# A change to a kernel

A Trainium2 kernel in raw Bass. Each change is traced through the code before it is run; then its result is given, and at the end why.

## The inputs

The reference program's inputs, by name, type and shape:

~~~text
dense_ctx: float32 [2048, 16]
ids: int32 [2048, 39]
tbl_0: float32 [1250, 16]
tbl_1: float32 [1250, 16]
tbl_2: float32 [125000, 16]
tbl_3: float32 [125000, 16]
tbl_4: float32 [12500, 16]
tbl_5: float32 [125000, 16]
tbl_6: float32 [125000, 16]
tbl_7: float32 [125000, 16]
tbl_8: float32 [1250, 16]
tbl_9: float32 [12500, 16]
tbl_10: float32 [12500, 16]
tbl_11: float32 [12500, 16]
tbl_12: float32 [12500, 16]
tbl_13: float32 [12500, 16]
tbl_14: float32 [1000, 16]
tbl_15: float32 [1000, 16]
tbl_16: float32 [125000, 16]
tbl_17: float32 [12500, 16]
tbl_18: float32 [1000, 16]
tbl_19: float32 [1000, 16]
tbl_20: float32 [1250, 16]
tbl_21: float32 [12500, 16]
tbl_22: float32 [1250, 16]
tbl_23: float32 [12500, 16]
tbl_24: float32 [12500, 16]
tbl_25: float32 [1250, 16]
tbl_26: float32 [125000, 16]
tbl_27: float32 [125000, 16]
tbl_28: float32 [1250, 16]
tbl_29: float32 [1250, 16]
tbl_30: float32 [12500, 16]
tbl_31: float32 [12500, 16]
tbl_32: float32 [12500, 16]
tbl_33: float32 [125000, 16]
tbl_34: float32 [125000, 16]
tbl_35: float32 [1250, 16]
tbl_36: float32 [125000, 16]
tbl_37: float32 [1250, 16]
tbl_38: float32 [1250, 16]
W_top1: float32 [272, 512]
b_top1: float32 [512]
W_top2: float32 [512, 256]
b_top2: float32 [256]
W_top3: float32 [256, 1]
L0_rec_w0: float32 [39, 39, 128]
L0_rec_w1: float32 [39, 64, 128]
L0_rec_w2: float32 [39, 64, 128]
L0_rec_b0: float32 [128]
L0_rec_b1: float32 [128]
L0_rec_b2: float32 [128]
~~~

## The kernel

This version passes the check below. Lines that stand in the diff are not repeated here, as marked.

~~~python
import concourse.bass as bass
from concourse import mybir
from contextlib import ExitStack
F32 = mybir.dt.float32
F32R = mybir.dt.float32r
I32 = mybir.dt.int32
ALU = mybir.AluOpType
ACT = mybir.ActivationFunctionType
BATCH, NF, D, S, K1 = 2048, 39, 16, 128, 64
DENSE, H1, H2 = 16, 512, 256
TB = 128
TILES = BATCH // TB
DC = 4
CPT = D // DC
N = DC * TB
R2 = 2 * NF
NO = 3
R0 = NO * NF
T0 = 7
LAST0 = 2 * NF
T1 = 20
# ... lines 22 to 33 stand in the diff
SPL = sorted(SPLIT)
PLAIN = [k for k in range(STEPS) if k not in SPLIT]
NS, NS_PRE = len(SPL), sum(L1B <= k < L2 for k in SPL)
# ... lines 37 to 44 stand in the diff
    return NS_PRE + NS * c + sum(s <= k for s in SPL) - (NS_PRE if end and k >= L2 else 0)
def group_no(c, layer, skipped=0):
# ... lines 47 to 53 stand in the diff
        def sb(name, shape, dt=F32):
            return ctx.enter_context(nc.sbuf_tensor(name, shape, dt))
        def pb(name, shape):
            return ctx.enter_context(nc.psum_tensor(name, shape, F32))
        def sem(name):
            return ctx.enter_context(nc.semaphore(name))
        ids_sb = sb("ids_sb", [TB, TILES, NF], I32)
        idx = sb("idx", [TB, NF], I32)
# ... lines 62 to 69 stand in the diff
        xk2 = sb("xk2", [128, N])
        P = sb("P", [128, RING, 2, N])
        Ph = sb("Ph", [128, RING, 2, N], F32R)
        Pl = sb("Pl", [128, RING, 2, N], F32R)
        w0 = sb("w0", [R0, T0, S])
        wp = sb("wp", [128, len(PLAIN), 2, S])
        wh = sb("wh", [128, NS, 2, S], F32R)
        wl = sb("wl", [128, NS, 2, S], F32R)
        bias = sb("bias", [S, 3])
        direct = sb("direct", [128, 3, DC, TB])
        half = sb("half", [128, 2, TB])
        feat = sb("feat", [128, 2, BATCH])
        ident = sb("ident", [128, 128])
        wt3 = sb("wt3", [128, H2 // 128])
        bt1 = sb("bt1", [128, H1 // 128])
        bt2 = sb("bt2", [128, H2 // 128])
        xflat = xb[:, :, :, :].rearrange("p q j n -> p (q j n)")
        at = [0]
# ... lines 88 to 94 stand in the diff
        wt1 = xt[:, 0:2, :]
        wt1d = xt[0:DENSE, 2, :]
        wt2 = xt[:, 3:5, :].rearrange("p a (b n) -> p (a b) n", n=H2)
        h1 = xt[:, 8:16, :].rearrange("p (u m) n -> p u m n", u=2)
# ... lines 99 to 108 stand in the diff
        weights_made = sem("weights_made")
        incident = sem("incident")
        idx_ready = sem("idx_ready")
        gathered = sem("gathered")
        high_done = sem("high_done")
        emb2_ready = sem("emb2_ready")
# ... lines 115 to 122 stand in the diff
        steps_done = sem("steps_done")
        squares_done = sem("squares_done")
        xk1_ready = sem("xk1_ready")
        xk2_ready = sem("xk2_ready")
        z_read = sem("z_read")
        folds = sem("folds")
        dense_in = sem("dense_in")
        mlp_in = sem("mlp_in")
        m1_ready = sem("m1_ready")
        m1_read = sem("m1_read")
        m2_ready = sem("m2_ready")
        m2_read = sem("m2_read")
        m3_ready = sem("m3_ready")
        m3_read = sem("m3_read")
        out_done = sem("out_done")
        block = ctx.enter_context(nc.Block())
        def dram_pair(k):
            if k >= L2:
# ... lines 141 to 158 stand in the diff
            sp.dma_start(wt2, wt2_d.rearrange("(t p) n -> p t n", p=128)).then_inc(mlp_in, 16)
            sp.wait_ge(products, CREDIT + all_steps - (PAIRS - PRE - 2))
            sp.dma_start(dense, dense_d).then_inc(dense_in, 16)
            sp.wait_ge(m3_read, BATCH // N)
            sp.dma_start(out.rearrange("(a n) o -> a (n o)", a=1), y_sb).then_inc(out_done, 16)
            sp.wait_ge(out_done, 16)
        @block.gpsimd
        def _(pool):
            for layer in range(3):
                pool.memset(direct[:, layer], 0.0).then_inc(folds, 3)
            pool.memset(ident[:, :], 0.0).then_inc(idx_ready, 1)
            pool.wait_ge(idx_ready, 1)
            pool.affine_select(out=ident[:, :], in_=ident[:, :], compare_op=ALU.not_equal, fill=1.0, base=0,
                               pattern=[[-1, 128]], channel_multiplier=1).then_inc(idx_ready, 1)
            pool.wait_ge(ids_in, 16)
            def settle():
                pool.sem_inc(settled, 1)
            def pick_ids(T):
                settle()
                pool.tensor_copy(idx[:, :], ids_sb[:, bass.ds(T, 1), :].rearrange("p a f -> p (a f)"))\
                    .then_inc(idx_ready, 1)
                pool.wait_ge(idx_ready, T + 3)
                settle()
            def gather(f):
                pool.indirect_dma_start(emb[:, f, :], None, tables[f],
                                        bass.IndirectOffsetOnAxis(ap=idx[:, f:f + 1], axis=0)).then_inc(gathered, 16)
            def split_emb(T):
                pool.wait_ge(gathered, (T + 1) * (16 * NF))
                settle()
                src = emb[:, :, :].rearrange("p f d -> p d f")
                pool.tensor_copy(emb2[:, :, 0, :].bitcast(F32R), src).then_inc(high_done, 1)
                pool.wait_ge(high_done, T + 1)
                pool.tensor_tensor(emb2[:, :, 1, :].bitcast(F32R), src, emb2[:, :, 0, :], ALU.subtract)\
                    .then_inc(emb2_ready, 1)
            def fold(n, layer, T, q):
                rows, col = {0: (slice(0, K1), 0), 1: (slice(K1, S), 0), 2: (slice(0, S), 1)}[layer]
                pool.wait_ge(z_read, Z_CREDIT + n + 1)
                r = direct[rows, layer]
                h = half[rows]
                f = feat[rows, col, bass.ds(T * TB, TB)]
                pool.tensor_tensor(h, r[:, 0:2], r[:, 2:4], ALU.add).then_inc(folds, 1)
                pool.wait_ge(folds, FOLD_CREDIT + 3 * n + 1)
                settle()
                if q == 0:
                    pool.tensor_tensor(f, h[:, 0], h[:, 1], ALU.add).then_inc(folds, 2)
                else:
                    pool.tensor_tensor(f, f, h[:, 0], ALU.add).then_inc(folds, 1)
                    pool.wait_ge(folds, FOLD_CREDIT + 3 * n + 2)
                    settle()
                    pool.tensor_tensor(f, f, h[:, 1], ALU.add).then_inc(folds, 1)
                pool.wait_ge(folds, FOLD_CREDIT + 3 * n + 3)
                settle()
            pick_ids(0)
            for f in range(NF):
                gather(f)
            split_emb(0)
            for g in range(2):
                fold(g, 0, 0, g)
            def tile(T, first=False, last=False):
                if not last:
                    pool.wait_ge(emb2_ready, T + 1)
                    pick_ids(T + 1)
                G = T * PER["group"] + 1
                for c in range(CPT):
                    skipped = int(last and c == CPT - 1)
                    if not (first and c == 0):
                        fold(G + group_no(c, 2, skipped), 2, T - (c == 0), (c - 1) % CPT)
                    if not last and c < 2:
                        for f in range(20 * c, min(20 * c + 20, NF)):
                            gather(f)
                        pool.wait_ge(gathered, 16 * (NF * (T + 1) + min(20 * c + 20, NF)))
                    fold(G + group_no(c, 1, skipped), 1, T, c)
                    if not last and c == 1:
                        pool.wait_ge(aux_ready, T * PER["aux"] + AUX * (c + 2) + 1)
                        split_emb(T + 1)
                    if not (last and c >= 2):
                        fold(G + group_no(c, 0), 0, T + (c + 2) // CPT, (c + 2) % CPT)
            tile(0, first=True)
            with pool.Fori(1, TILES - 1) as T:
                tile(T)
            tile(TILES - 1, last=True)
            fold(TILES * PER["group"] - 1, 2, TILES - 1, CPT - 1)
        @block.scalar
# ... lines 242 to 260 stand in the diff
            def relu(layer, chunk, n, before, z):
                lo, hi = slice(0, K1), slice(K1, S)
                b = bias[:, layer:layer + 1]
                if layer < 2:
                    xk, ready = ((xk1[:, chunk % 2], xk1_ready), (xk2, xk2_ready))[layer]
                    act.activation(xk[lo, :], z[lo], ACT.Relu, bias=b[lo])
                    act.activation(xk[hi, :], z[lo], ACT.Relu, bias=b[lo]).then_inc(ready, 1)
                rows_in = slice(0, S) if layer == 2 else hi
                rows_out = (lo, hi, slice(0, S))[layer]
# ... lines 270 to 287 stand in the diff
                G = T * PER["group"] + 1
                for c in range(CPT):
                    end = last and c == CPT - 1
# ... lines 291 to 313 stand in the diff
                            relu(2, c - 1, n, None if first and c == 1 else n - 3 + skipped, z_ps[:, (c - 1) % 2])
                        if k == RELU1_AT:
                            act.wait_ge(steps_done, T * PER["step"] + step_no(c, L1B - 1) + 1)
                            n = G + group_no(c, 1, skipped)
                            relu(1, c, n, None if first and c == 0 else n - 3 + skipped, z_ps[:, c % 2])
                        if k in SPLIT and not (end and L1B <= k < L2):
                            round_(T, step_no(c, k, end))
                        if k == RELU0_AT and not no0:
                            act.wait_ge(squares_done, T * CPT + c + 3)
                            n = G + group_no(c, 0)
                            relu(0, c + 2, n, n - (2 if first and c == 0 else 3), z0_ps)
            tile(0, first=True)
            with act.Fori(1, TILES - 1) as T:
                tile(T)
            tile(TILES - 1, last=True)
            act.wait_ge(steps_done, all_steps)
            n = TILES * PER["group"] - 1
            relu(2, CPT - 1, n, n - 2, z_ps[:, (CPT - 1) % 2])
            for s in range(BATCH // N + 2):
                if s < BATCH // N:
                    for m in range(H1 // 128):
# ... lines 335 to 352 stand in the diff
            dve.wait_ge(weights_in, 16 * n_loads)
# ... lines 354 to 364 stand in the diff
                    .then_inc(products, 1)
            def low(T, s, count):
                dve.wait_ge(rounded, T * PER["split"] + count)
                dve.tensor_tensor(Pl[:, s % RING], P[:, s % RING], Ph[:, s % RING], ALU.subtract)\
# ... lines 369 to 375 stand in the diff
            if L2 - 1 in SPLIT:
                low(0, PRE - 1, NS_PRE)
            def tile(T, last=False):
                for c in range(CPT):
                    end = last and c == CPT - 1
                    waiting = None
                    for k in range(STEPS):
                        if end and L1B <= k < L2:
                            if waiting:
                                low(T, *waiting)
                                waiting = None
                            continue
                        s = step_no(c, k, end)
                        if k == L1B:
                            dve.wait_ge(xk1_ready, T * CPT + c + 2)
# ... lines 391 to 397 stand in the diff
                        elif k < L2:
                            product(T, s, x_slot(c + 1, k - L1B), xk1[:, (c + 1) % 2])
                        else:
                            product(T, s, x_slot(c, k - L2), xk2[:, :])
                        if waiting:
                            low(T, *waiting)
                        waiting = (s, splits_to(c, k, end)) if k in SPLIT else None
                    if waiting:
                        low(T, *waiting)
            with dve.Fori(0, TILES - 1) as T:
                tile(T)
# ... lines 409 to 432 stand in the diff
                    for j in range(2):
                        m = pe.matmul(z, wp[:, PLAIN.index(k), j, :], P[:, s % RING, j, :], start=start and j == 0,
                                      stop=stop and j == 1)
                else:
                    q = SPL.index(k)
                    pe.wait_ge(rounded, T * PER["split"] + count)
                    for j in range(2):
                        for i, w in enumerate((wh, wl)):
                            pe.matmul(z, w[:, q, j, :], Ph[:, s % RING, j, :], start=start and i + j == 0, stop=False)
                    pe.wait_ge(low_ready, T * PER["split"] + count)
                    for j in range(2):
                        m = pe.matmul(z, wh[:, q, j, :], Pl[:, s % RING, j, :], start=False, stop=stop and j == 1)
                m.then_inc(steps_done, 1)
# ... lines 446 to 480 stand in the diff
                    end = last and c == CPT - 1
                    no0 = last and c >= 2
# ... lines 483 to 515 stand in the diff
                            pe.wait_ge(z_read, Z_CREDIT + G + group_no(c, 2) + 1)
                        if k == L2:
                            pe.wait_ge(z_read, Z_CREDIT + G + group_no(c, 1, skipped) + 1)
                        contract(T, step_no(c, k, end), k, splits_to(c, k, end),
                                 z_ps[:, (c + 1) % 2, :] if L1B <= k < L2 else z, k in (L1B, L2), k in (L1B - 1, STEPS - 1))
            tile(0, first=True)
            with pe.Fori(1, TILES - 1) as T:
                tile(T)
            tile(TILES - 1, last=True)
            groups = TILES * PER["group"]
            pe.wait_ge(z_read, Z_CREDIT + groups)
            pe.wait_ge(folds, FOLD_CREDIT + 3 * groups)
            pe.wait_ge(mlp_in, 3 * 16)
            for s in range(BATCH // N + 2):
                if s < BATCH // N:
                    cols = slice(s * N, (s + 1) * N)
# ... lines 532 to 538 stand in the diff
                            pe.wait_ge(dense_in, 16)
                        pe.matmul(o_, wt1d[:, m * 128:(m + 1) * 128], dense[:, cols], start=False, stop=True)\
                            .then_inc(m1_ready, 1)
                if 1 <= s <= BATCH // N:
                    pe.wait_ge(m1_read, 4 * s)
                    for m in range(H2 // 128):
# ... lines 545 to 551 stand in the diff
                    pe.wait_ge(m2_read, 2 * (s - 1))
# ... lines 553 to 559 stand in the diff
    import numpy as np
    import concourse.bacc as bacc
# ... lines 562 to 570 stand in the diff
    for t in range(T0):
        for r in range(NO):
            offset = NO * t + r
            if offset > NF // 2:
                continue
            j = (i + offset) % NF
            sel0[:, i, t, r, i] = 1
            sel0[:, j, t, r, i] = 1
            w0a[r, :, t] = w[i, j]
            if offset:
# ... lines 581 to 596 stand in the diff
        "dense": np.ascontiguousarray(a["dense_ctx"].T),
        "wt1": a["W_top1"], "bt1": np.ascontiguousarray(a["b_top1"].reshape(H1 // 128, 128).T),
        "wt2": a["W_top2"], "bt2": np.ascontiguousarray(a["b_top2"].reshape(H2 // 128, 128).T),
        "wt3": np.ascontiguousarray(a["W_top3"].reshape(H2 // 128, 128).T),
    }
    names = list(arrays)
    for f in range(NF):
        arrays[f"tbl_{f}"] = a[f"tbl_{f}"]
    nc = bacc.Bacc("TRN2", target_bir_lowering=False, num_devices=1)
# ... lines 606 to 610 stand in the diff
~~~

## The check

Each version is built for the chip and then run in the instruction-level simulator with its race detector on. The run must end, and the outputs must be finite and agree with the reference within bounds. A version can fail by a data race, a semaphore race, a deadlock, NaN or inf, wrong values, a read of memory that it has not written, or a refusal by the build. The simulator fills memory that was never written with NaN and refuses most reads of bytes that still belong to an earlier tile.

## Change 1, to the kernel above

~~~diff
--- before.py
+++ after.py
@@ -22,12 +22,11 @@
 PAIRS = T1 // 2
 PRE = 4
 L1B, L2, STEPS = PAIRS - PRE, PAIRS, 2 * PAIRS
-SPLIT = {0, 1, 2, 4, 5, 6, 7, 8, 10, 11, 12, 13, 15, 16, 17, 18}
-SEL_AHEAD, COPY_AHEAD = 6, 4
-assert SEL_AHEAD - 2 == PRE == COPY_AHEAD
+SPLIT = {0, 2, 4, 5, 7, 8, 10, 11, 13, 14, 16, 17, 18}
 RING = 4
 XSLOTS = PAIRS + PRE
-TRANSPOSE_AT, X2_AT = 0, 2
+TRANSPOSE_AT, X2_AT = 0, 1
+ROWS_AT, ROWS_COPY_AT = 2, 3
 SUM_AT = [3, 5, 7, 9, 11, 12, 14]
 SQUARE_LAG, CONTRACT_LAG = 2, 3
 RELU2_AT, RELU1_AT, RELU0_AT = 3, 9, 19
@@ -37,8 +36,9 @@
 CREDIT = 2
 FOLD_CREDIT = 9
 Z_CREDIT = 1
-AUX = 1 + T0
-PER = dict(step=STEPS * CPT, split=NS * CPT, group=3 * CPT, sel=PAIRS * CPT, aux=AUX * CPT)
+AUX = 2 + T0
+SCRATCH = 4
+PER = dict(step=STEPS * CPT, split=NS * CPT, group=3 * CPT, aux=AUX * CPT)
 def step_no(c, k, end=False):
     return PRE + STEPS * c + k - (PRE if end and k >= L2 else 0)
 def splits_to(c, k, end=False):
@@ -47,7 +47,9 @@
     return 3 * c + {2: 0, 1: 1, 0: 2}[layer] - skipped
 def x_slot(chunk, p):
     return PRE * (chunk % 2) + p if p < PRE else PRE + p
-def build(nc, ids, tables, sel0_d, sel1_d, inc_d, w0a_d, w0b_d, w1_d, w2_d, b_d, dense_d, wt1_d, bt1_d, wt2_d, bt2_d,
+def fills(T, c, p):
+    return 2 * T + c // 2 + 1 if p < PRE else CPT * T + c + 1
+def build(nc, ids, tables, x0_dram, sel0_d, inc_d, w0a_d, w0b_d, w1_d, w2_d, b_d, dense_d, wt1_d, bt1_d, wt2_d, bt2_d,
           wt3_d, out):
     ctx = ExitStack()
     with ctx:
@@ -62,8 +64,8 @@
         emb = sb("emb", [TB, NF, D])
         emb2 = sb("emb2", [TB, D, 2, NF])
         x2 = sb("x2", [R2, 2, N], F32R)
-        sel0 = sb("sel0", [R2, T0, R0], F32R)
-        sel1 = sb("sel1", [R2, T1, 128], F32R)
+        sel0 = sb("sel0", [R2, T0 + 1, R0], F32R)
+        rows_sb = sb("rows_sb", [NF, 2, N])
         sq = sb("sq", [R0, 2, N])
         xb = sb("xb", [128, XSLOTS, 2, N])
         xk1 = sb("xk1", [128, 2, N])
@@ -88,7 +90,7 @@
         def stage(rows, a, b):
             at[0] += a * b
             return xflat[0:rows, at[0] - a * b:at[0]].rearrange("p (a b) -> p a b", b=b)
-        sel0_st, sel1_st, inc = stage(R2, T0, R0), stage(R2, T1, 128), stage(R0, T0, NF)
+        sel0_st, inc = stage(R2, T0 + 1, R0), stage(R0, T0, NF)
         w0a_st, w0b_st = stage(R0, T0, S), stage(R0, T0, S)
         w_st = stage(128, NS, 2 * S).rearrange("p q (j m) -> p q j m", j=2)
         xt = xb[:, :, :, :].rearrange("p q j n -> p (q j) n")
@@ -99,10 +101,11 @@
         dense = xt[0:DENSE, 16:20, :].rearrange("p t n -> p (t n)")
         h2 = xt[:, 20:24, :].rearrange("p (u m) n -> p u m n", u=2)
         y_sb = xt[0:1, 24:28, :].rearrange("p t n -> p (t n)")
-        xb_ps = pb("xb_ps", [128, 2, 2, N])
-        z_ps = pb("z_ps", [128, 2, N])
-        z0_ps = pb("z0_ps", [128, N])
-        aux_ps = pb("aux_ps", [128, N])
+        ps = pb("ps", [128, 8, N])
+        z_ps = ps[:, 0:2, :]
+        z0_ps = ps[:, 2, :]
+        aux_ps = ps[:, 3:5, :]
+        m1_ps, m2_ps, m3_ps = ps[:, 4:8, :], ps[:, 0:2, :], ps[:, 3, :]
         ids_in = sem("ids_in")
         weights_in = sem("weights_in")
         parts_made = sem("parts_made")
@@ -115,8 +118,9 @@
         settled = sem("settled")
         aux_ready = sem("aux_ready")
         aux_read = sem("aux_read")
-        sel_ready = sem("sel_ready")
-        xb_copied = sem("xb_copied")
+        rows_written = sem("rows_written")
+        rows_settled = sem("rows_settled")
+        xb_in = [sem(f"xb_in_{q}") for q in range(XSLOTS)]
         products = sem("products")
         rounded = sem("rounded")
         low_ready = sem("low_ready")
@@ -141,18 +145,51 @@
                 return w2_d[:, 2 * (k - L2):2 * (k - L2) + 2, :]
             p = (k + PRE) % PAIRS
             return w1_d[:, 2 * p:2 * p + 2, :]
-        n_loads = 9 + STEPS
+        n_loads = 8 + STEPS
         all_steps = TILES * PER["step"]
         @block.sync
         def _(sp):
             sp.dma_start(ids_sb[:, :, :], ids.rearrange("(t p) f -> p t f", p=TB)).then_inc(ids_in, 16)
-            for dst, src in ((w0a_st, w0a_d), (w0b_st, w0b_d), (inc, inc_d), (sel0_st, sel0_d), (sel1_st, sel1_d),
+            for dst, src in ((w0a_st, w0a_d), (w0b_st, w0b_d), (inc, inc_d), (sel0_st, sel0_d),
                              (bias[:, :], b_d), (wt3[:, :], wt3_d), (bt1[:, :], bt1_d), (bt2[:, :], bt2_d)):
                 sp.dma_start(dst, src).then_inc(weights_in, 16)
             for q, k in enumerate(SPL):
                 sp.dma_start(w_st[:, q], dram_pair(k)).then_inc(weights_in, 16)
             for q, k in enumerate(PLAIN):
                 sp.dma_start(wp[:, q], dram_pair(k)).then_inc(weights_in, 16)
+            def write_rows(T, c):
+                sp.wait_ge(aux_read, T * PER["aux"] + AUX * c + 2)
+                sp.dma_start(x0_dram[c % SCRATCH, 0:NF, :], rows_sb[:, c % 2, :]).then_inc(rows_written, 16)
+                sp.wait_ge(rows_written, 16 * (T * CPT + c + 1))
+                sp.sem_inc(rows_settled, 1)
+            def spread(c, p):
+                q = x_slot(c, p)
+                for j in range(2):
+                    h = 4 * p + j
+                    src = x0_dram[c % SCRATCH, h:h + 3:2, :] if h + 2 < NF else x0_dram[c % SCRATCH, h:h + 1, :]
+                    n = src.shape[0]
+                    sp.dma_start(xb[j * K1:(j + 1) * K1, q, 0:n, :], src.unsqueeze(0).broadcast_to([K1, n, N]))\
+                        .then_inc(xb_in[q], 16)
+            sp.wait_ge(weights_made, 4)
+            sp.wait_ge(parts_made, 2)
+            for c in range(2):
+                write_rows(0, c)
+                for p in range(PRE if c else PAIRS):
+                    spread(c, p)
+            def tile(T, last=False):
+                for c in range(CPT):
+                    if not (last and c >= 2):
+                        write_rows(T, c + 2)
+                    if last and c == CPT - 1:
+                        continue
+                    for p in range(PAIRS):
+                        if last and c == 2 and p < PRE:
+                            continue
+                        sp.wait_ge(products, T * PER["step"] + step_no(c, L2 + p) + 1 + CREDIT)
+                        spread(c + 2 if p < PRE else c + 1, p)
+            with sp.Fori(0, TILES - 1) as T:
+                tile(T)
+            tile(TILES - 1, last=True)
             sp.wait_ge(products, CREDIT + PRE + all_steps - STEPS)
             sp.dma_start(wt1, wt1_d[0:256, :].rearrange("(t p) n -> p t n", p=128)).then_inc(mlp_in, 16)
             sp.dma_start(wt1d, wt1_d[256:272, :]).then_inc(mlp_in, 16)
@@ -242,19 +279,18 @@
         def _(act):
             act.wait_ge(weights_in, 16 * n_loads)
             act.activation(sel0[:, :, :], sel0_st, ACT.Copy).then_inc(parts_made, 1)
-            act.activation(sel1[:, :, :], sel1_st, ACT.Copy).then_inc(parts_made, 1)
             act.activation(wh[:, :, :, :], w_st, ACT.Copy).then_inc(parts_made, 1)
             act.activation(half[0:1, 0, 0:1], bias[0:1, 0:1], ACT.Copy).then_inc(z_read, Z_CREDIT)
-            def copy_x2(number, slot):
-                act.wait_ge(aux_ready, number + 1)
-                act.activation(x2[:, slot, :], aux_ps[0:R2, :], ACT.Copy).then_inc(aux_read, 1)
-            def square(number, t):
+            def copy_x2(T, number, slot):
+                act.wait_ge(aux_ready, T * PER["aux"] + number + 1)
+                act.activation(x2[:, slot, :], aux_ps[0:R2, number % 2, :], ACT.Copy).then_inc(aux_read, 1)
+            def copy_rows(T, number, slot):
+                act.wait_ge(aux_ready, T * PER["aux"] + number + 1)
+                act.activation(rows_sb[:, slot, :], aux_ps[0:NF, number % 2, :], ACT.Copy).then_inc(aux_read, 1)
+            def square(T, number, t):
                 rows = LAST0 if t == T0 - 1 else R0
-                act.wait_ge(aux_ready, number + 1)
-                act.activation(sq[0:rows, t % 2, :], aux_ps[0:rows, :], ACT.Square).then_inc(aux_read, 1)
-            def copy_xb(T, v, slot):
-                act.wait_ge(sel_ready, T * PER["sel"] + v + 1)
-                act.activation(xb[:, slot], xb_ps[:, v % 2], ACT.Copy).then_inc(xb_copied, 1)
+                act.wait_ge(aux_ready, T * PER["aux"] + number + 1)
+                act.activation(sq[0:rows, t % 2, :], aux_ps[0:rows, number % 2, :], ACT.Square).then_inc(aux_read, 1)
             def round_(T, s):
                 act.wait_ge(products, T * PER["step"] + s + 1 + CREDIT)
                 act.activation(Ph[:, s % RING], P[:, s % RING], ACT.Copy).then_inc(rounded, 1)
@@ -270,18 +306,14 @@
                 act.wait_ge(folds, FOLD_CREDIT + (3 * before + 1 if before is not None else 0))
                 act.activation(direct[rows_out, layer].rearrange("p d b -> p (d b)"), z[rows_in], ACT.Relu,
                                bias=b[rows_in]).then_inc(z_read, 1)
-            act.wait_ge(weights_made, 4)
             for g in range(2):
-                copy_x2(AUX * g, g)
+                copy_x2(0, AUX * g, g)
+                copy_rows(0, AUX * g + 1, g)
                 for t in range(T0):
-                    square(AUX * g + 1 + t, t)
-                for v in (0, 1) if g == 0 else range(2, PRE):
-                    copy_xb(0, v, v)
+                    square(0, AUX * g + 2 + t, t)
                 act.wait_ge(squares_done, g + 1)
                 relu(0, g, g, g - 1 if g else None, z0_ps)
             for s in range(PRE):
-                if s < COPY_AHEAD:
-                    copy_xb(0, PRE + s, x_slot(0, PRE + s))
                 if L1B + s in SPLIT:
                     round_(0, s)
             def tile(T, first=False, last=False):
@@ -291,23 +323,15 @@
                     no0 = last and c >= 2
                     skipped = int(end)
                     for k in range(STEPS):
-                        v = k + COPY_AHEAD
-                        if v < PAIRS and not (end and v >= L1B):
-                            if v < L1B:
-                                act.wait_ge(products, T * PER["step"] + step_no(c - 1, L2 + PRE + v) + 1 + CREDIT)
-                                copy_xb(T, PRE + PAIRS * c + v, x_slot(c, PRE + v))
-                            else:
-                                copy_xb(T, PRE + PAIRS * c + v, x_slot(c + 1, v - L1B))
-                        if v >= STEPS and not end:
-                            v -= STEPS
-                            act.wait_ge(products, T * PER["step"] + step_no(c, L2 + PRE + v) + 1 + CREDIT)
-                            copy_xb(T, PRE + PAIRS * (c + 1) + v, x_slot(c + 1, PRE + v))
-                        aux = T * PER["aux"] + AUX * (c + 2)
+                        aux = AUX * (c + 2)
                         if k == X2_AT and not no0:
-                            copy_x2(aux, c % 2)
+                            copy_x2(T, aux, c % 2)
+                        if k == ROWS_COPY_AT and not no0:
+                            act.wait_ge(rows_written, 16 * (T * CPT + c + 1))
+                            copy_rows(T, aux + 1, c % 2)
                         if k - SQUARE_LAG in SUM_AT and not no0:
                             t = SUM_AT.index(k - SQUARE_LAG)
-                            square(aux + 1 + t, t)
+                            square(T, aux + 2 + t, t)
                         if k == RELU2_AT and not (first and c == 0):
                             act.wait_ge(steps_done, T * PER["step"] + step_no(c - 1, STEPS - 1) + 1)
                             n = G + group_no(c, 2, skipped)
@@ -335,18 +359,18 @@
                         act.wait_ge(m1_ready, 4 * s + m + 1)
                         if s >= 2:
                             act.wait_ge(m2_ready, 2 * (s - 1))
-                        act.activation(h1[:, s % 2, m, :], xb_ps[:, m // 2, m % 2, :], ACT.Relu,
+                        act.activation(h1[:, s % 2, m, :], m1_ps[:, m, :], ACT.Relu,
                                        bias=bt1[:, m:m + 1]).then_inc(m1_read, 1)
                 if 1 <= s <= BATCH // N:
                     for m in range(H2 // 128):
                         act.wait_ge(m2_ready, 2 * (s - 1) + m + 1)
                         if s >= 3:
                             act.wait_ge(m3_ready, s - 2)
-                        act.activation(h2[:, (s - 1) % 2, m, :], z_ps[:, m, :], ACT.Relu,
+                        act.activation(h2[:, (s - 1) % 2, m, :], m2_ps[:, m, :], ACT.Relu,
                                        bias=bt2[:, m:m + 1]).then_inc(m2_read, 1)
                 if s >= 2:
                     act.wait_ge(m3_ready, s - 1)
-                    act.activation(y_sb[0:1, (s - 2) * N:(s - 1) * N], aux_ps[0:1, :], ACT.Copy).then_inc(m3_read, 1)
+                    act.activation(y_sb[0:1, (s - 2) * N:(s - 1) * N], m3_ps[0:1, :], ACT.Copy).then_inc(m3_read, 1)
         @block.vector
         def _(dve):
             dve.memset(half[:, 1, 0:1], 0.0).then_inc(products, CREDIT)
@@ -354,11 +378,11 @@
             dve.tensor_tensor(w0a_st, w0a_st, w0b_st, ALU.add).then_inc(weights_made, 1)
             dve.wait_ge(weights_made, 1)
             dve.tensor_scalar(w0[:, :, :], w0a_st, 0.5, None, ALU.mult).then_inc(weights_made, 1)
-            dve.wait_ge(parts_made, 3)
+            dve.wait_ge(parts_made, 2)
             dve.tensor_tensor(wl[:, :, :, :], w_st, wh[:, :, :, :], ALU.subtract).then_inc(weights_made, 1)
             dve.wait_ge(incident, 1)
             dve.wait_ge(weights_made, 2)
-            dve.scalar_tensor_tensor(out=w0[0:NF, 0, :], in0=aux_ps[0:NF, 0:S], scalar=-0.5, in1=w0a_st[0:NF, 0, :],
+            dve.scalar_tensor_tensor(out=w0[0:NF, 0, :], in0=aux_ps[0:NF, 0, 0:S], scalar=-0.5, in1=w0a_st[0:NF, 0, :],
                                      op0=ALU.mult, op1=ALU.add).then_inc(weights_made, 1)
             def product(T, s, slot, xk):
                 dve.tensor_tensor(P[:, s % RING], xb[:, slot], xk.unsqueeze(1).broadcast_to([128, 2, N]), ALU.mult)\
@@ -369,7 +393,7 @@
                     .then_inc(low_ready, 1)
             dve.wait_ge(xk1_ready, 1)
             for s in range(PRE):
-                dve.wait_ge(xb_copied, s + 1)
+                dve.wait_ge(xb_in[s], 32)
                 product(0, s, s, xk1[:, 0])
                 if s and L1B + s - 1 in SPLIT:
                     low(0, s - 1, sum(L1B <= q < L1B + s for q in SPL))
@@ -391,7 +415,8 @@
                         if k == L2:
                             dve.wait_ge(xk2_ready, T * CPT + c + 1)
                         if k < L2:
-                            dve.wait_ge(xb_copied, T * PER["sel"] + PRE + PAIRS * c + k + 1)
+                            ch, p = (c, PRE + k) if k < L1B else (c + 1, k - L1B)
+                            dve.wait_ge(xb_in[x_slot(ch, p)], 32 * fills(T, ch, p))
                         dve.wait_ge(steps_done, T * PER["step"] + s - RING + 1)
                         if k < L1B:
                             product(T, s, x_slot(c, PRE + k), xk1[:, c % 2])
@@ -409,24 +434,20 @@
             tile(TILES - 1, last=True)
         @block.tensor
         def _(pe):
-            def transposes(quarter):
+            def transposes(number, quarter):
                 for d in range(DC):
-                    m = pe.transpose(aux_ps[0:R2, d * TB:(d + 1) * TB],
+                    m = pe.transpose(aux_ps[0:R2, number % 2, d * TB:(d + 1) * TB],
                                      emb2[:, quarter * DC + d, :, :].rearrange("p a f -> p (a f)"), ident[:, :])
                 m.then_inc(aux_ready, 1)
-            def sums(t, slot):
-                rows = LAST0 if t == T0 - 1 else R0
-                pe.matmul(aux_ps[0:rows, :], sel0[:, t, 0:rows], x2[:, slot, :], start=True, stop=True)\
+            def sums(number, t, slot):
+                rows = LAST0 if t >= T0 - 1 else R0
+                pe.matmul(aux_ps[0:rows, number % 2, :], sel0[:, t, 0:rows], x2[:, slot, :], start=True, stop=True)\
                     .then_inc(aux_ready, 1)
             def contract0(t):
                 rows = LAST0 if t == T0 - 1 else R0
-                m = pe.matmul(z0_ps[:, :], w0[0:rows, t, :], sq[0:rows, t % 2, :], start=t == 0, stop=t == T0 - 1)
+                m = pe.matmul(z0_ps, w0[0:rows, t, :], sq[0:rows, t % 2, :], start=t == 0, stop=t == T0 - 1)
                 if t == T0 - 1:
                     m.then_inc(squares_done, 1)
-            def select(v, p, slot):
-                for j in range(2):
-                    m = pe.matmul(xb_ps[:, v % 2, j, :], sel1[:, 2 * p + j, :], x2[:, slot, :], start=True, stop=True)
-                m.then_inc(sel_ready, 1)
             def contract(T, s, k, count, z, start, stop):
                 if k not in SPLIT:
                     pe.wait_ge(products, T * PER["step"] + s + 1 + CREDIT)
@@ -446,35 +467,31 @@
             pe.wait_ge(weights_in, 16 * n_loads)
             pe.wait_ge(weights_made, 1)
             for t in range(T0):
-                m = pe.matmul(aux_ps[0:NF, 0:S], inc[:, t, :], w0a_st[:, t, :], start=t == 0, stop=t == T0 - 1)
+                m = pe.matmul(aux_ps[0:NF, 0, 0:S], inc[:, t, :], w0a_st[:, t, :], start=t == 0, stop=t == T0 - 1)
             m.then_inc(incident, 1)
             pe.wait_ge(weights_made, 4)
-            pe.wait_ge(parts_made, 2)
+            pe.wait_ge(parts_made, 1)
             pe.wait_ge(idx_ready, 2)
             pe.wait_ge(emb2_ready, 1)
             for g in range(2):
+                number = AUX * g
                 if g:
-                    pe.wait_ge(aux_read, AUX * g)
-                transposes(g)
+                    pe.wait_ge(aux_read, number - 1)
+                transposes(number, g)
+                pe.wait_ge(aux_read, number + 1)
+                sums(number + 1, T0, g)
                 for t in range(T0):
-                    pe.wait_ge(aux_read, AUX * g + 1 + t)
-                    sums(t, g)
+                    pe.wait_ge(aux_read, number + 1 + t)
+                    sums(number + 2 + t, t, g)
                     if t:
                         if t == 1:
                             pe.wait_ge(z_read, Z_CREDIT + g)
+                        pe.wait_ge(aux_read, number + 2 + t)
                         contract0(t - 1)
                 pe.wait_ge(aux_read, AUX * (g + 1))
                 contract0(T0 - 1)
-                for v in (0, 1) if g == 0 else range(2, PRE):
-                    if v >= 2:
-                        pe.wait_ge(xb_copied, v - 1)
-                    select(v, v, 0)
-            for s in range(-2, PRE):
-                v = s + SEL_AHEAD
-                pe.wait_ge(xb_copied, v - 1)
-                select(v, v, 0)
-                if s >= 0:
-                    contract(0, s, L1B + s, sum(L1B <= q <= L1B + s for q in SPL), z_ps[:, 0, :], s == 0, False)
+            for s in range(PRE):
+                contract(0, s, L1B + s, sum(L1B <= q <= L1B + s for q in SPL), z_ps[:, 0, :], s == 0, False)
             def tile(T, first=False, last=False):
                 G = T * PER["group"] + 1
                 for c in range(CPT):
@@ -483,33 +500,26 @@
                     skipped = int(end)
                     z = z_ps[:, c % 2, :]
                     for k in range(STEPS):
-                        v = k + SEL_AHEAD
-                        cv = c
-                        if v >= STEPS:
-                            v, cv = v - STEPS, c + 1
-                        if v < PAIRS and not (end and (cv > c or v >= L1B)):
-                            n = PRE + PAIRS * cv + v
-                            pe.wait_ge(xb_copied, T * PER["sel"] + n - 1)
-                            if v < L1B:
-                                select(n, PRE + v, cv % 2)
-                            else:
-                                select(n, v - L1B, (cv + 1) % 2)
-                        aux = T * PER["aux"] + AUX * (c + 2)
+                        number = AUX * (c + 2)
+                        aux = T * PER["aux"] + number
                         if k == TRANSPOSE_AT and not no0:
                             pe.wait_ge(emb2_ready, T + 1 + (c + 2) // CPT)
-                            pe.wait_ge(aux_read, aux)
-                            transposes((c + 2) % CPT)
+                            pe.wait_ge(aux_read, aux - 1)
+                            transposes(number, (c + 2) % CPT)
+                        if k == ROWS_AT and not no0:
+                            pe.wait_ge(aux_read, aux + 1)
+                            sums(number + 1, T0, c % 2)
                         if k - CONTRACT_LAG in SUM_AT and not no0:
                             t = SUM_AT.index(k - CONTRACT_LAG)
                             if t == 0:
                                 n = G + group_no(c - 1, 0) if not (first and c == 0) else 1
                                 pe.wait_ge(z_read, Z_CREDIT + n + 1)
-                            pe.wait_ge(aux_read, aux + 2 + t)
+                            pe.wait_ge(aux_read, aux + 3 + t)
                             contract0(t)
                         if k in SUM_AT and not no0:
                             t = SUM_AT.index(k)
                             pe.wait_ge(aux_read, aux + 1 + t)
-                            sums(t, c % 2)
+                            sums(number + 2 + t, t, c % 2)
                         if end and L1B <= k < L2:
                             continue
                         if k == L1B and not (first and c == 0):
@@ -532,7 +542,7 @@
                     for m in range(H1 // 128):
                         if s:
                             pe.wait_ge(m1_read, 4 * (s - 1) + m + 1)
-                        o_ = xb_ps[:, m // 2, m % 2, :]
+                        o_ = m1_ps[:, m, :]
                         for t in range(2):
                             pe.matmul(o_, wt1[:, t, m * 128:(m + 1) * 128], feat[:, t, cols], start=t == 0, stop=False)
                         if s == 0 and m == 0:
@@ -545,7 +555,7 @@
                         if s >= 2:
                             pe.wait_ge(m2_read, 2 * (s - 2) + m + 1)
                         for t in range(H1 // 128):
-                            i = pe.matmul(z_ps[:, m, :], wt2[:, t, m * 128:(m + 1) * 128], h1[:, (s - 1) % 2, t, :],
+                            i = pe.matmul(m2_ps[:, m, :], wt2[:, t, m * 128:(m + 1) * 128], h1[:, (s - 1) % 2, t, :],
                                           start=t == 0, stop=t == H1 // 128 - 1)
                         i.then_inc(m2_ready, 1)
                 if s >= 2:
@@ -553,7 +563,7 @@
                     if s >= 3:
                         pe.wait_ge(m3_read, s - 2)
                     for t in range(H2 // 128):
-                        i = pe.matmul(aux_ps[0:1, :], wt3[:, t:t + 1], h2[:, (s - 2) % 2, t, :],
+                        i = pe.matmul(m3_ps[0:1, :], wt3[:, t:t + 1], h2[:, (s - 2) % 2, t, :],
                                       start=t == 0, stop=t == H2 // 128 - 1)
                     i.then_inc(m3_ready, 1)
 def kernel(**inputs):
@@ -562,9 +572,9 @@
     from concourse.bass_utils import run_bass_kernel_spmd
     a = {k: np.ascontiguousarray(v) for k, v in inputs.items()}
     i = np.arange(NF)
-    sel0 = np.zeros((2, NF, T0, NO, NF), np.float32)
+    sel0 = np.zeros((2, NF, T0 + 1, NO, NF), np.float32)
+    sel0[:, i, T0, 0, i] = 1
     inc = np.zeros((NO, NF, T0, NF), np.float32)
-    sel1 = np.zeros((2, NF, T1, 2, K1), np.float32)
     w = a["L0_rec_w0"]
     w0a = np.zeros((NO, NF, T0, S), w.dtype)
     w0b = np.zeros((NO, NF, T0, S), w.dtype)
@@ -581,16 +591,13 @@
                 w0b[r, :, t] = w[j, i]
                 inc[r, i, t, i] = 1
                 inc[r, i, t, j] = 1
-    for t in range(T1):
-        for j in range(2):
-            sel1[:, min(2 * t + j, NF - 1), t, j] = 1
     def tiled(w):
         p = np.zeros((2 * T1, K1, S), w.dtype)
         p[:NF] = w
         return np.ascontiguousarray(p.reshape(T1, 2 * K1, S).transpose(1, 0, 2))
     arrays = {
         "ids": a["ids"],
-        "sel0": sel0.reshape(R2, T0, R0), "sel1": sel1.reshape(R2, T1, 128), "inc": inc.reshape(R0, T0, NF),
+        "sel0": sel0.reshape(R2, T0 + 1, R0), "inc": inc.reshape(R0, T0, NF),
         "w0a": w0a.reshape(R0, T0, S), "w0b": w0b.reshape(R0, T0, S),
         "w1": tiled(a["L0_rec_w1"]), "w2": tiled(a["L0_rec_w2"]),
         "b": np.ascontiguousarray(np.stack([a["L0_rec_b0"], a["L0_rec_b1"], a["L0_rec_b2"]], axis=1)),
@@ -606,5 +613,6 @@
     ap = {k: nc.dram_tensor(f"{k}_in", v.shape, mybir.dt.from_np(v.dtype), kind="ExternalInput").ap()
           for k, v in arrays.items()}
     out = nc.dram_tensor("y_out", (BATCH, 1), F32, kind="ExternalOutput").ap()
-    build(nc, ap["ids"], [ap[f"tbl_{f}"] for f in range(NF)], *[ap[k] for k in names[1:]], out)
+    x0_dram = nc.dram_tensor("x0_dram", (SCRATCH, NF, N), F32, kind="Internal").ap()
+    build(nc, ap["ids"], [ap[f"tbl_{f}"] for f in range(NF)], x0_dram, *[ap[k] for k in names[1:]], out)
     return run_bass_kernel_spmd(nc, [{f"{k}_in": v for k, v in arrays.items()}], core_ids=[0]).results[0]["y_out"]
~~~

### Trace

1. Hunks in diff order.
 - Constants: SPLIT falls from 16 to 13 entries; AUX goes from 8 to 9; SCRATCH=4 is new; `fills` is new; `sel` leaves PER.
 - Buffers: sel0 gains an eighth block; sel1 goes; `rows_sb` [39,2,512] and DRAM `x0_dram` [4,39,512] are new.
 - Staging in xb: sel1_st goes.
 - PSUM: one `ps` of 8 banks: z 0-1, z0 2, aux 3-4, m1 4-7, m2 0-1, m3 3.
 - Semaphores: sel_ready and xb_copied go; rows_written, rows_settled and xb_in[14] come.
 - SP: n_loads drops by one; write_rows and spread are added.
 - ACT: the sel1 copy and copy_xb go; copy_rows is added; numbers pick an aux bank.
 - DVE: waits xb_in instead of xb_copied; parts_made goes to 2.
 - PE: select goes; a sums call with t=T0 and new aux thresholds come.
 - MLP: PSUM views renamed.
 - Host: sel1 goes; sel0[:, i, T0, 0, i]=1 comes.

2. Setup counts. SP loads w0a, w0b, inc, sel0, bias, wt3, bt1, bt2: 8, and `n_loads = 8 + STEPS` matches with 13+7=20 pair loads. parts_made now comes only from sel0 and wh: 2, which DVE and SP await, while PE awaits 1. ACT makes sel0 before wh, so PE's value of 1 would mean sel0; PE also waits `weights_made` 4, whose wl step follows parts_made 2. This closes.

3. Does spread overwrite staging still in use? SP waits `weights_made` 4 and `parts_made` 2. The fourth weights_made waits on `incident`, so PE's reads of inc and w0a_st are finished; sel0_st and w_st are read by the two Copies and by the wl subtract. Nothing staged is read afterwards.

4. Aux banks. Can a PE write meet a pending ACT read? With aux=9g, transposes wait `aux_read` >= aux-1, so the previous user of that bank, number aux-2, has been read. The T0 sums wait aux+1, covering aux-1. sums(t), number aux+2+t, waits aux+1+t, covering aux+t. PER aux is 36, even, so `number % 2` stays consistent across T. contract0(t) waits aux+3+t, which is square t's count.
 The sq slots: square(t+2) follows sums(t+2), issued at k=7,9,11,12,14 for t=0..4; contract0(t) sits at 6,8,10,12,14 and is printed before sums within one k. The Trainium skill states matmuls complete in program order, so the slot is free. No conflict.

5. DRAM rows. write_rows(0,0) waits aux_read >= 2, meaning copy_x2 and copy_rows of chunk 0. The SP wait `rows_written` >= 16*(T*CPT+c+1) stands before the spreads that read those rows. rows_sb slot c%2 is rewritten for chunk c+2 after ACT waits rows_written for chunk c. Scratch slot reuse: write_rows for chunk c+2 comes after SP saw the last layer-2 product of chunk c-1, and DVE had consumed all spreads of chunk c-2 by then. Ordered.

6. xb_in counts. Each fill has two DMAs of 16, so 32. Slot x_slot(c,p) for p<4 is filled every second chunk: T=0,c=0 gives 1; c=4 in tile 0 gives 2*0+2+1=3, and chunk 4 is the third even chunk. For p>=4, T=5,c=2 gives 23, and global chunk 22 is the 23rd. Each refill waits for the product that read the prior fill, so increments from two fills cannot mix. In the last tile c=2 skips p<4 and c=3 skips all; DVE skips L1B..L2 at its last chunk. SP's write_rows(T,c+2) needs ACT at k=3 of chunk c, whose inputs were spread earlier, so no cycle appears.

7. Which bytes does spread write? `h = 4 * p + j`, and the destination is `xb[j*K1:(j+1)*K1, q, 0:n, :]`. p=0: j=0 rows 0,2, j=1 rows 1,3, n=2. p=5: rows 20,22 and 21,23, n=2. p=9, j=0: h=36, 38<39, so rows 36,38, n=2. p=9, j=1: h=37, h+2=39 is not below 39, so `x0_dram[..., h:h+1:2, :]` gives n=1. Only `xb[64:128, 13, 0, :]` is written (x_slot(c,9)=13). Old select took field min(39,38)=38 for the other half.

8. Does anything else write `xb[64:128, 13, 1, :]` before its read? Its flat offsets are 13*1024+512 = 13824 to 14335. Staging takes sel0 8*117=936, inc 7*39=273, w0a and w0b 2*896=1792, w_st 13*256=3328: in all 6329. It stops in slot 6. The memsets printed cover `direct`, `ident` and one column of `half`. The MLP tiles reach slots 0-13 at most by `xt[..., 24:28]`, y_sb, on partition 0 and at the end. No writer exists for partitions 64-127.

9. Is the half read? `product` reads `xb[:, slot]`, both pair members and all 128 partitions. k=5 in layer 1 (p=PRE+5=9, slot 13) and k=19 in layer 2 read it. The DVE wait passes at 32, since two DMAs did run. P[64:128, s%4, 1, :] becomes NaN times xk1, NaN.

10. Do the zero weights hide it? `tiled` leaves field 39 as zero, and k=5 and 19 are in PLAIN, so `contract` multiplies wp (zero rows on partitions 64-127, j=1) by P. 0 times NaN is NaN, and the sum over partitions spreads it to every output row of z. Relu then puts it into direct and xk2, `fold` carries it into feat, and the MLP reads feat into y. Had the stale bytes been finite, zero weights would have made the omission harmless; on memory never written they are not. The first such product is step 5 of chunk 0 in tile 0.

11. MLP PSUM: m1 covers bank 4, formerly aux, after PE waits for all z_read and folds; the aux reads precede those. No collision. The broadcast source of 64 by n by 512 is a repeat, which the skill allows a source, and each destination element is named once.

12. Weighing: orderings in steps 3 to 6 hold, so no race or hang precedes. The unwritten half of slot 13 is certain on every schedule, in the first chunk. It is a read of unwritten bytes, but it shows itself as NaN from the memory fill, in P and in the outputs. The forecast is NaN.

Verdict before the run: it produces NaN or inf (chance of passing: 4 in 100).

### Result

The version read memory that it had not written, or went out of bounds.

~~~text
RuntimeError: Attempt to read data for sbuf tensor xb (id: 14) accessed memory that's partially uninitialized
~~~

## Trying a fix

Steps 7 to 9 found it. The message's `xb`, "partially uninitialized", fits `xb[64:128, 13, 1, :]`, which `product` reads but `spread` skips for h=37 with n=1. One repair is to supply finite bytes; taking rows 37 and 38 restores the removed select's `min(39, 38)` without another writer.

~~~diff
--- before.py
+++ after.py
@@ -167,5 +167,5 @@
                 for j in range(2):
                     h = 4 * p + j
-                    src = x0_dram[c % SCRATCH, h:h + 3:2, :] if h + 2 < NF else x0_dram[c % SCRATCH, h:h + 1, :]
+                    src = x0_dram[c % SCRATCH, h:h + 3:2, :] if h + 2 < NF else x0_dram[c % SCRATCH, h:h + 2, :]
                     n = src.shape[0]
                     sp.dma_start(xb[j * K1:(j + 1) * K1, q, 0:n, :], src.unsqueeze(0).broadcast_to([K1, n, N]))\
~~~

For h=37 the slice now has rows 37 and 38, so n=2 and both members of slot 13 are written. Row 38 meets the zero weights of field 39 and adds zero. The DMA count stays two per fill, so the 32 per fill holds, and no buffer grows. The remaining risk is a race or a stall among the new DRAM waits, which the early stop could have hidden; the recounted thresholds close. Chance of passing: 85 in 100.

The patched version passed the check.

The run confirms that the unwritten half was the fault and that no second failure shows in the simulator; the patched version was not run on a chip. The patch cures the fault: the p=9, j=1 DMA now carries two rows, so every fill of slot 13 writes both members. It adds no wait or buffer and gives up nothing of the change except moving one padding row. No other place needs mending: h=37 is the one index that took the one-row branch.

## Why change 1 failed

The rule comes from the code and the message: most reads, `product`'s among them, must cover only written bytes, and a semaphore count does not show which bytes were written. The one-row DMA still raised `xb_in[13]` by its 16, so the wait for 32 passed. The message names no instruction; likely it is DVE's product at k=5, chunk 0.

`product` also stands in the passing kernel. There `copy_xb` wrote the whole slot, and sel1 repeated field 38 for the missing field.

On a chip the harm depends on leftover bytes: `tiled` leaves field 39's weights zero, so finite leftovers vanish, but NaN or inf would spread. Not run.

The trace in hindsight. Steps 7 to 9 found the fault before the run, and step 8's 6329 and 13824 recount correctly. Step 7 misquotes one slice: the code has `h:h + 1` with no step, though n=1 stands. Two claims are false. Step 10: "k=5 and 19 are in PLAIN"; SPLIT contains 5, and PLAIN is 1, 3, 6, 9, 12, 15, 19. So k=5 goes through Ph and Pl with wh and wl, though the zero-weight argument stands either way. Step 12: "it shows itself as NaN"; the simulator refused the read of xb first. That stop does not confirm the race and hang checks of steps 3 to 6, but the patched version keeps the waits and counts they examine and passed, in the simulator only.

To carry over. When DMAs of a computed row count replace a copy that filled a whole slot, run the last index by hand and compare the bytes written with the bytes the consumer reads; a full semaphore count and zero weights do not show that the slot was filled.
